# A change to a kernel

A Trainium2 kernel in raw Bass. Each change is traced through the code before it is run; then its result is given, and at the end why.

## The inputs

From the reference program:

~~~python
kernel_name = 'mk_adj_resnorm_d2_adj_r2_614c04'
~~~

The reference program's inputs, by name, type and shape:

~~~text
x: float32 [8, 1024, 128]
adj: float32 [1024, 1024]
L0_gnn_Theta1: float32 [640, 128]
L0_gnn_bias: float32 [128]
L1_gnn_W: float32 [128, 128]
L1_gnn_a_src: float32 [128, 1]
L1_gnn_a_dst: float32 [128, 1]
~~~

## The kernel

This version passes the check below. Parts that the changes do not touch are left out, as marked.

~~~python
from contextlib import ExitStack
import concourse.bass as bass
from concourse import mybir
F32, F32R, BF16, U8 = mybir.dt.float32, mybir.dt.float32r, mybir.dt.bfloat16, mybir.dt.uint8
ALU = mybir.AluOpType
ACT = mybir.ActivationFunctionType
P = 128
B, N, F = 8, 1024, 128
K = N // P
PAIR = 2
GROUPS = B // PAIR
SLOTS = 2 * K
STEPS = PAIR * K
RING = 8
HB, MB = 2, 3
BANK = 512
HW = F + 3
PVW = F + 1
# ... lines 19 to 29 stand in the diff
    def level(self, t, i):
        return (t - self.first) * (self.per * self.unit) + (i + 1) * self.unit
def wait(eng, signal, t, i, up=None):
    level = signal.level(t, i)
    if up is not None:
        if not isinstance(level, int):
            register = eng.alloc_register()
            eng.reg_mov(register, level)
            level = register
        eng.wait_ge(up, 1)
    eng.wait_ge(signal.sem, level)
    if up is not None and not isinstance(level, int):
        eng.free_register(level)
def chebyshev_then_attention(nc, x, xt, adj, adjt, theta, bias, w, wt, a_src, a_dst, ident_in, out):
    with ExitStack() as ctx:
        def sb(name, shape, dt=F32):
            return ctx.enter_context(nc.sbuf_tensor(name, shape, dt))
        def sem(name):
            return ctx.enter_context(nc.semaphore(name))
        a_hi = sb("a_hi", [P, K, N], F32R)
        a_lo = sb("a_lo", [P, K, N], F32R)
        neg = sb("neg", [P, K, N], BF16)
        mask_t = sb("mask_t", [P, K, N], U8)
        y_hi = sb("y_hi", [P, K, PAIR * F], F32R)
        y_lo = sb("y_lo", [P, K, PAIR * F], F32R)
        z_hi = sb("z_hi", [P, K, PAIR * F], F32R)
        z_lo = sb("z_lo", [P, K, PAIR * F], F32R)
        xt_sb = sb("xt_sb", [P, K, PAIR, P])
        xn = sb("xn", [P, PAIR, K, F])
        xres = sb("xres", [P, PAIR, K, F])
# ... lines 60 to 65 stand in the diff
        t0 = sb("t0", [P, F])
        w_aug = sb("w_aug", [P, F + 2])
        ones = sb("ones", [P, P], F32R)
        bias_r = sb("bias_r", [P, PAIR * F], F32R)
        minus_half = sb("minus_half", [P, 2 * K])
        stats1 = sb("stats1", [P, PAIR, 6])
        mv1 = sb("mv1", [P, K, PAIR, 2])
        rstd1 = sb("rstd1", [P, K, PAIR])
        nmr1 = sb("nmr1", [P, K, PAIR])
        stats2 = sb("stats2", [P, PAIR, K, 6])
        mv2 = sb("mv2", [P, PAIR, K, 2])
        rstd2 = sb("rstd2", [P, PAIR, K])
        nmr2 = sb("nmr2", [P, PAIR, K])
        d_col = sb("d_col", [P, PAIR, K])
        d02 = sb("d02", [P, PAIR, K])
        dmax = sb("dmax", [P, K])
        logit = sb("logit", [P, K])
        m_col = sb("m_col", [P, K])
        ab_col = sb("ab_col", [P, PAIR, 2, K])
        rsum = sb("rsum", [P, PAIR, K])
        hop_ps = ctx.enter_context(nc.psum_tensor("hop_ps", [P, HB, BANK], F32))
        misc_ps = ctx.enter_context(nc.psum_tensor("misc_ps", [P, MB, BANK], F32))
        pv_ps = ctx.enter_context(nc.psum_tensor("pv_ps", [P, PV_BANKS, BANK], F32))
        d_row = nc.dram_tensor("d_row", [PAIR, P, K], F32, kind="Internal").ap()
        ab_row = nc.dram_tensor("ab_row", [PAIR, P, 2, K], F32, kind="Internal").ap()
        consts_in, theta_in = sem("consts_in"), sem("theta_in")
        a_in = [sem(f"a_in{k}") for k in range(K)]
        at_in = [sem(f"at_in{k}") for k in range(K)]
        a_hi_done, a_lo_done, neg_done, mask_done = sem("a_hi_done"), sem("a_lo_done"), sem("neg_done"), sem("mask_done")
        theta_done, wa_mm, w_done, half_done, bias_done, dve_setup = (
            sem("theta_done"), sem("wa_mm"), sem("w_done"), sem("half_done"), sem("bias_done"), sem("dve_setup"))
        xt_in = [Signal(sem(f"xt_in{c}"), 1, 0, 16) for c in range(K)]
        x_in = Signal(sem("x_in"), 1, 0, 16)
        y_mm, y_hi_done, y_lo_done = (Signal(sem(s), K, 0) for s in ("y_mm", "y_hi_done", "y_lo_done"))
        hop_mm = Signal(sem("hop_mm"), SLOTS, 0)
# ... lines 101 to 130 stand in the diff
        @block.sync
        def _(sp):
            for k in range(K):
                sp.dma_start(ring[:, k, :], adj[:, k, :]).then_inc(a_in[k], 16)
            for dst, src in ((ident[:], ident_in), (w_aug[:, 0:F], w)):
                sp.dma_start(dst, src).then_inc(consts_in, 16)
            sp.dma_start(xres[:, 1, 0, :], wt).then_inc(consts_in, 16)
            sp.dma_start(xres[:, 1, 1, 0:1], a_src).then_inc(consts_in, 16)
            sp.dma_start(xres[:, 1, 1, 1:2], a_dst).then_inc(consts_in, 16)
            sp.dma_start(xres[0:1, 1, 2, :], bias).then_inc(consts_in, 16)
            sp.dma_start(xres[1:2, 1, 2, :], bias).then_inc(consts_in, 16)
            sp.dma_start(xn[:], x[0]).then_inc(x_in.sem, 16)
            for k in range(K):
                sp.wait_ge(a_hi_done, k + 1)
# ... lines 145 to 177 stand in the diff
            pool.wait_ge(half_done, 1)
            def rstd1_of(t, c):
                wait(pool, mv1_done, t, c, half_done)
                nc.gpsimd.tensor_scalar(rstd1[:, c, :], mv1[:, c, :, 1], EPS, 1.0, ALU.add, ALU.mult)
                nc.gpsimd.tensor_scalar(nmr1[:, c, :], mv1[:, c, :, 0], -1.0, 0.0, ALU.mult, ALU.add).then_inc(eps1_done.sem, 1)
                wait(pool, eps1_done, t, c)
                nc.gpsimd.tensor_tensor(rstd1[:, c, :], rstd1[:, c, :], minus_half[:, 0:PAIR], ALU.pow).then_inc(rstd1_done.sem, 1)
                wait(pool, rstd1_done, t, c)
                nc.gpsimd.tensor_tensor(nmr1[:, c, :], nmr1[:, c, :], rstd1[:, c, :], ALU.mult).then_inc(nmr1_done.sem, 1)
            def norm2_of(t, b):
                wait(pool, mv2_done, t, b, half_done)
                nc.gpsimd.tensor_scalar(rstd2[:, b], mv2[:, b, :, 1], EPS, 1.0, ALU.add, ALU.mult)
                nc.gpsimd.tensor_scalar(nmr2[:, b], mv2[:, b, :, 0], -1.0, 0.0, ALU.mult, ALU.add).then_inc(eps2_done.sem, 1)
                wait(pool, eps2_done, t, b)
                nc.gpsimd.tensor_tensor(rstd2[:, b], rstd2[:, b], minus_half[:, 0:K], ALU.pow).then_inc(rstd2_done.sem, 1)
                wait(pool, rstd2_done, t, b)
# ... lines 194 to 216 stand in the diff
            act.dma_start(xres[:, 0, 0:5, :], theta).then_inc(theta_in, 16)
            for c in range(K):
                act.dma_start(xt_sb[:, c], xt[0][:, c]).then_inc(xt_in[c].sem, 16)
            def split_a_hi(k):
                act.wait_ge(a_in[k], 16)
                nc.scalar.copy(a_hi[:, k, :], ring[:, k, :]).then_inc(a_hi_done, 1)
            for k in range(K // 2):
                split_a_hi(k)
            def copy_y_hi(t, c):
                wait(act, y_mm, t, c)
                if not (isinstance(t, int) and t == 0):
                    wait(act, hop_mm, t - 1, K - 1)
                nc.scalar.copy(y_hi[:, c, :], misc_ps[:, c % MB, 0:PAIR * F]).then_inc(y_hi_done.sem, 1)
            def copy_z_hi(t, c):
                wait(act, hop_mm, t, c)
                if not (isinstance(t, int) and t == 0):
                    wait(act, hop_mm, t - 1, SLOTS - 1)
                nc.scalar.copy(z_hi[:, c, :], hop_ps[:, c % HB, 0:PAIR * F]).then_inc(z_hi_done.sem, 1)
            def normalise0(t, c):
                wait(act, nmr1_done, t, c)
                for b in range(PAIR):
                    last = nc.scalar.activation(xn[:, b, c, :], xn[:, b, c, :], ACT.Identity,
# ... lines 239 to 252 stand in the diff
            def exp(t, s):
                wait(act, z_done, t, s)
                nc.scalar.activation(ring[:, s % RING, :], ring[:, s % RING, :], ACT.Exp).then_inc(exp_done.sem, 1)
            def elu_parts(t, b):
                wait(act, rsum_done, t, b)
                flat = rows_ab[:, b]
                for i in range(K):
                    src = pv_ps[:, i // PV_PER_BANK, (i % PV_PER_BANK) * PVW + 1:(i % PV_PER_BANK + 1) * PVW]
# ... lines 261 to 305 stand in the diff
        @block.tensor
        def _(pe):
            pe.wait_ge(consts_in, 16 * 7)
            nc.tensor.matmul(pv_ps[:, 0, 0:2], xres[:, 1, 0, :], xres[:, 1, 1, 0:2], start=True, stop=True).then_inc(wa_mm, 1)
            pe.wait_ge(theta_done, 3)
            def transpose_x(t, c, layer0):
                wait(pe, xn_done, t - 1, c)
                misc_free(pe, t, K + c, layer0)
                for b in range(PAIR):
                    mm = nc.tensor.transpose(misc_ps[:, (K + c) % MB, b * P:(b + 1) * P], xn[:, b, c, :], ident[:])
# ... lines 316 to 322 stand in the diff
                    mm = nc.tensor.matmul(misc_ps[:, (2 * K + i) % MB, e * 256:e * 256 + F + 2],
                                          ring[:, XT_TILE + b, k * P:(k + 1) * P], w_aug[:], start=True, stop=True)
                mm.then_inc(h_mm.sem, 1)
            def project_y(t, c):
                wait(pe, xt_in[c], t, 0)
                misc_free(pe, t, c, True)
                for b in range(PAIR):
                    mm = nc.tensor.matmul(misc_ps[:, c % MB, b * F:(b + 1) * F], xt_sb[:, c, b, :], t24[:],
                                          start=True, stop=True)
                mm.then_inc(y_mm.sem, 1)
            def hop(t, first, together):
                second = first >= K
                hi, lo = (z_hi, z_lo) if second else (y_hi, y_lo)
                th = t0 if second else t13
                prev = first - HB
                if prev >= K:
                    wait(pe, x1_done, t, prev - K)
                elif prev >= 0:
                    wait(pe, z_lo_done, t, prev)
                elif not (isinstance(t, int) and t == 0):
                    wait(pe, x1_done, t - 1, prev + K)
                for k in range(K):
                    if first % K == 0:
                        wait(pe, z_lo_done if second else y_lo_done, t, k)
                    if isinstance(t, int) and first == 0:
                        pe.wait_ge(a_hi_done, k + 1)
                        pe.wait_ge(a_lo_done, k + 1)
                    for slot in range(first, first + together):
                        c = slot % K
                        dst = hop_ps[:, slot % HB, 0:PAIR * F]
                        for n, (sta, mov) in enumerate(((a_hi, hi), (a_hi, lo), (a_lo, hi))):
                            last = k == K - 1 and n == 2
                            if last:
                                for b in range(PAIR):
                                    nc.tensor.matmul(dst[:, b * F:(b + 1) * F], xt_sb[:, c, b, :], th[:],
                                                     start=False, stop=False)
                                if second:
                                    nc.tensor.matmul(dst, ones[:], bias_r[:], start=False, stop=False)
                            mm = nc.tensor.matmul(dst, sta[:, k, c * P:(c + 1) * P], mov[:, k, :],
# ... lines 362 to 399 stand in the diff
            v = nc.vector
            chain = [0]
            def link(ins):
                chain[0] += 1
                ins.then_inc(dve_setup, 1)
                dve.wait_ge(dve_setup, chain[0])
            dve.wait_ge(theta_in, 16)
            th = xres[:, 0]
            link(v.tensor_tensor(t24[:], th[:, 2, :], th[:, 4, :], ALU.add))
            v.tensor_tensor(t0[:], th[:, 0, :], t24[:], ALU.subtract).then_inc(theta_done, 1)
            v.tensor_tensor(t13[:], th[:, 1, :], th[:, 3, :], ALU.add).then_inc(theta_done, 1)
            dve.wait_ge(theta_done, 2)
            v.tensor_scalar(t24[:], t24[:], 2.0, None, ALU.mult).then_inc(theta_done, 1)
            dve.wait_ge(consts_in, 16 * 7)
            link(v.memset(haug[:, :, :, 0:1], 1.0))
            link(v.memset(xres[:, 1, 3, :], 1.0))
            link(v.tensor_copy(ones[:], xres[:, 1, 3, :]))
            link(v.memset(xres[:, 1, 4, :], 0.0))
            link(v.tensor_copy(bias_r[:, 0:F], xres[:, 1, 4, :]))
            link(v.tensor_copy(bias_r[:, F:2 * F], xres[:, 1, 4, :]))
            two = slice(0, 2)
            link(v.tensor_copy(bias_r[two, 0:F], xres[two, 1, 2, :]))
            link(v.tensor_tensor(xres[two, 1, 3, :], xres[two, 1, 2, :], bias_r[two, 0:F].bitcast(F32), ALU.subtract))
            link(v.tensor_scalar(xres[two, 1, 4, :], bias_r[two, 0:F].bitcast(F32), ident[two, 0:1], None, ALU.mult))
            for b in range(PAIR):
                link(v.scalar_tensor_tensor(bias_r[two, b * F:(b + 1) * F], xres[two, 1, 3, :], ident[two, 1:2],
                                            xres[two, 1, 4, :], ALU.mult, ALU.add))
            def split_a_lo(k):
                dve.wait_ge(a_hi_done, k + 1)
                v.tensor_tensor(a_lo[:, k, :], ring[:, k, :], a_hi[:, k, :].bitcast(F32), ALU.subtract).then_inc(a_lo_done, 1)
            def neg_of(k):
                dve.wait_ge(a_lo_done, k + 1)
                link(v.tensor_scalar(neg[:, k, :], ring[:, k, :], 0.0, MASKED, ALU.is_le, ALU.mult))
                diag = ring[:, k, k * P:(k + 1) * P]
                link(v.tensor_tensor(diag, diag, ident[:], ALU.add))
                v.tensor_scalar(neg[:, k, k * P:(k + 1) * P], diag, 0.0, MASKED, ALU.is_le, ALU.mult).then_inc(neg_done, 1)
            def mask_of(k):
                dve.wait_ge(at_in[k], 16)
                link(v.tensor_scalar(mask_t[:, k, :], ring[:, k, :], 0.0, None, ALU.is_gt))
                diag = ring[:, k, k * P:(k + 1) * P]
                link(v.tensor_tensor(diag, diag, ident[:], ALU.add))
                v.tensor_scalar(mask_t[:, k, k * P:(k + 1) * P], diag, 0.0, None, ALU.is_gt).then_inc(mask_done, 1)
            def sub_y_lo(t, c):
                wait(dve, y_hi_done, t, c)
                v.tensor_tensor(y_lo[:, c, :], misc_ps[:, c % MB, 0:PAIR * F], y_hi[:, c, :].bitcast(F32),
                                ALU.subtract).then_inc(y_lo_done.sem, 1)
            def sub_z_lo(t, c):
                wait(dve, z_hi_done, t, c)
                v.tensor_tensor(z_lo[:, c, :], hop_ps[:, c % HB, 0:PAIR * F], z_hi[:, c, :].bitcast(F32),
                                ALU.subtract).then_inc(z_lo_done.sem, 1)
            def residual0(t, c):
                if c == 0:
                    wait(dve, x_in, t, 0)
                wait(dve, hop_mm, t, K + c)
                v.scalar_tensor_tensor(xn[:, :, c, :], hop_ps[:, c % HB, 0:PAIR * F].rearrange("p (b f) -> p b f", b=PAIR),
                                       0.0, xn[:, :, c, :], ALU.max, ALU.add).then_inc(x1_done.sem, 1)
                wait(dve, x1_done, t, c)
                for b in range(PAIR):
                    last = v.bn_stats(stats1[:, b, :], xn[:, b, c, :])
                last.then_inc(bn1_done.sem, 1)
                wait(dve, bn1_done, t, c, theta_done)
                for b in range(PAIR):
                    last = v.bn_aggr(mv1[:, c, b, :], stats1[:, b, :])
                last.then_inc(mv1_done.sem, 1)
            def d_columns(t, b):
                wait(dve, h_ev, t, (b + 1) * K // 2 - 1)
                v.tensor_copy(d_col[:, b, :], haug[:, b, :, F + 2])
                v.tensor_scalar(d02[:, b, :], haug[:, b, :, F + 2], ALPHA, None, ALU.mult).then_inc(d_ready.sem, 1)
# ... lines 468 to 474 stand in the diff
                wait(dve, max_done, t, b * K + k, theta_done)
            def ab_columns(t, b):
                s = haug[:, b, :, F + 1]
                v.tensor_tensor(logit[:], s, dmax[:], ALU.add).then_inc(logit_done.sem, 1)
                wait(dve, logit_done, t, b)
                v.scalar_tensor_tensor(m_col[:], logit[:], ALPHA, logit[:], ALU.mult, ALU.max).then_inc(m_done.sem, 1)
                wait(dve, m_done, t, b)
                v.tensor_tensor(ab_col[:, b, 0, :], s, m_col[:], ALU.subtract)
                v.scalar_tensor_tensor(ab_col[:, b, 1, :], s, ALPHA, m_col[:], ALU.mult, ALU.subtract).then_inc(ab_ready.sem, 1)
            def exponent(t, s):
                b, k = divmod(s, K)
                if k == 0:
                    wait(dve, ab_in[b], t, 0)
                wait(dve, t2_done, t, s)
                tile = ring[:, s % RING, :].rearrange("p (k q) -> p k q", k=K)
                v.scalar_tensor_tensor(tile, rows_ab[:, b].rearrange("p a n -> p (a n)").rearrange("p (q a k) -> p a k q", a=2, k=K)[:, 0],
                                       haug[:, b, k, F + 2:F + 3], tile, ALU.add, ALU.max).then_inc(z_done.sem, 1)
            def mask_p(t, s):
                wait(dve, exp_done, t, s)
                v.scalar_tensor_tensor(ring[:, s % RING, :], ring[:, s % RING, :], 1.0, mask_t[:, s % K, :],
                                       ALU.min, ALU.mult).then_inc(p_done.sem, 1)
            def row_sums(t, b):
                wait(dve, pv_mm, t, (b + 1) * K - 1)
                for bank in range(PV_BANKS):
                    lo, hi = bank * PV_PER_BANK, min(K, (bank + 1) * PV_PER_BANK)
                    last = v.reciprocal(rsum[:, b, lo:hi], pv_ps[:, bank, 0:(hi - lo - 1) * PVW + 1:PVW])
# ... lines 501 to 514 stand in the diff
                    last = v.bn_aggr(mv2[:, b, k, :], stats2[:, b, k, :])
# ... lines 516 to 556 stand in the diff
    import concourse.bacc as bacc
    from concourse.bass_utils import run_bass_kernel_spmd
    x, adj = np.asarray(inputs["x"]), np.asarray(inputs["adj"])
    theta, w = np.asarray(inputs["L0_gnn_Theta1"]), np.asarray(inputs["L1_gnn_W"])
    blocks = theta.shape[0] // F
    by_block = lambda a: a.reshape(P, K, P, K).transpose(0, 1, 3, 2).reshape(P, K, N)
    laid = {
        "x": x.reshape(GROUPS, PAIR, P, K, F).transpose(0, 2, 1, 3, 4),
        "xt": x.reshape(GROUPS, PAIR, P, K, F).transpose(0, 4, 3, 1, 2),
        "adj": by_block(adj),
        "adjt": by_block(adj.T),
        "theta": theta.reshape(blocks, F, F).transpose(1, 0, 2),
        "bias": np.asarray(inputs["L0_gnn_bias"]).reshape(1, F),
        "w": w,
        "wt": w.T,
        "a_src": np.asarray(inputs["L1_gnn_a_src"]),
        "a_dst": np.asarray(inputs["L1_gnn_a_dst"]),
        "ident_in": np.eye(P, dtype=np.float32),
    }
    laid = {name: np.ascontiguousarray(a) for name, a in laid.items()}
    nc = bacc.Bacc("TRN2", target_bir_lowering=False, num_devices=1)
    aps = {name: nc.dram_tensor(f"in_{name}", a.shape, mybir.dt.from_np(a.dtype), kind="ExternalInput").ap()
           for name, a in laid.items()}
    out = nc.dram_tensor("out_0", [GROUPS, P, PAIR, K, F], F32, kind="ExternalOutput").ap()
# ... lines 581 to 583 left out
    return got.reshape(GROUPS, P, PAIR, K, F).transpose(0, 2, 1, 3, 4).reshape(B, N, F)
~~~

## The check

Each version is built for the chip and then run in the instruction-level simulator with its race detector on. The run must end, and the outputs must be finite and agree with the reference within bounds. A version can fail by a data race, a semaphore race, a deadlock, NaN or inf, wrong values, a read of memory that it has not written, or a refusal by the build. The simulator fills memory that was never written with NaN and refuses most reads of bytes that still belong to an earlier tile.

## Change 1, to the kernel above

~~~diff
--- before.py
+++ after.py
@@ -19,11 +19,14 @@
 PV_PER_BANK = BANK // PVW
 PV_BANKS = -(-K // PV_PER_BANK)
 ALPHA, EPS, MASKED = 0.2, 1e-5, -1e30
-XT_TILE, D_TILE, JUNK_TILE = 3, 5, 7
-MAXES = {1: (0, (0, 1)), 2: (0, (2, 3)), 3: (0, (4, 5)), 4: (0, (6, 7)), 5: (1, (0, 1, 2)), 6: (1, (3, 4, 5)), 7: (1, (6, 7))}
-STEPS_IN = {slot: (2 * (slot - K), 2 * (slot - K) + 1) for slot in range(K, SLOTS)}
-PV_IN = {9: (0, 1), 10: (2, 3), 11: (4, 5), 12: (6, 7), 14: (8, 9, 10), 15: (11, 12, 13), SLOTS: (14, 15)}
-EPI_SLOT = 13
+XT_TILE, D_TILE = 0, 2
+LEFT = 12
+MAXES = {1: (0, (0, 1)), 2: (0, (2, 3)), 3: (0, (4, 5)), 5: (0, (6, 7)), 6: (1, (0, 1, 2)), 7: (1, (3, 4, 5)), 8: (1, (6, 7))}
+STEPS_IN = {8: (0,), 9: (1, 2), 10: (3, 4), 11: (5, 6), 12: (7, 8), 13: (9,), 14: (10,), 15: (11,)}
+PV_IN = {9: (0,), 10: (1, 2), 11: (3, 4), 12: (5, 6), 13: (7,), 15: (8, 9), SLOTS: (10, 11)}
+SUMS_SLOT = 14
+H1_SLOT = 2
+OLD_SUMS_SLOT, OLD_OUT_SLOT = 3, 4
 class Signal:
     def __init__(self, sem, per, first, unit=1):
         self.sem, self.per, self.first, self.unit = sem, per, first, unit
@@ -60,6 +63,7 @@
         haug = sb("haug", [P, PAIR, K, HW])
         rows_ab = sb("rows_ab", [P, PAIR, 2, N])
         ring = sb("ring", [P, RING, N])
+        junk = sb("junk", [P, N], BF16)
         ident = sb("ident", [P, P])
         t24 = sb("t24", [P, F])
         t13 = sb("t13", [P, F])
@@ -101,30 +105,32 @@
         z_hi_done, z_lo_done = (Signal(sem(s), K, 0) for s in ("z_hi_done", "z_lo_done"))
         x1_done, bn1_done, mv1_done, eps1_done, rstd1_done, nmr1_done, xn_done = (
             Signal(sem(s), K, 0) for s in ("x1_done", "bn1_done", "mv1_done", "eps1_done", "rstd1_done", "nmr1_done", "xn_done"))
-        tr_mm, xt_ev, h_mm, h_ev = (Signal(sem(s), K, 1) for s in ("tr_mm", "xt_ev", "h_mm", "h_ev"))
-        xres_in = Signal(sem("xres_in"), PAIR, 1, 16)
-        d_ready, ab_ready = (Signal(sem(s), PAIR, 1) for s in ("d_ready", "ab_ready"))
-        d_out, ab_out = (Signal(sem(s), PAIR, 1, 16) for s in ("d_out", "ab_out"))
-        d_in = [Signal(sem(f"d_in{b}"), 1, 1, 16) for b in range(PAIR)]
-        ab_in = [Signal(sem(f"ab_in{b}"), 1, 1, 16) for b in range(PAIR)]
-        max_done, logit_done, m_done = Signal(sem("max_done"), STEPS, 1), Signal(sem("logit_done"), PAIR, 1), Signal(sem("m_done"), PAIR, 1)
+        tr_mm, xt_ev, h_mm, h_ev = (Signal(sem(s), K, 0) for s in ("tr_mm", "xt_ev", "h_mm", "h_ev"))
+        xres_in = [Signal(sem(f"xres_in{b}"), 1, 0, 16) for b in range(PAIR)]
+        d_ready, ab_ready = (Signal(sem(s), PAIR, 0) for s in ("d_ready", "ab_ready"))
+        d_out, ab_out = (Signal(sem(s), PAIR, 0, 16) for s in ("d_out", "ab_out"))
+        d_in = [Signal(sem(f"d_in{b}"), 1, 0, 16) for b in range(PAIR)]
+        ab_in = [Signal(sem(f"ab_in{b}"), 1, 0, 16) for b in range(PAIR)]
+        max_done, logit_done, m_done = Signal(sem("max_done"), STEPS, 0), Signal(sem("logit_done"), PAIR, 0), Signal(sem("m_done"), PAIR, 0)
         t2_done, z_done, exp_done, p_done, pv_mm = (
-            Signal(sem(s), STEPS, 1) for s in ("t2_done", "z_done", "exp_done", "p_done", "pv_mm"))
+            Signal(sem(s), STEPS, 0) for s in ("t2_done", "z_done", "exp_done", "p_done", "pv_mm"))
         rsum_done, elu_done, w_sum, y_done, bn2_done, mv2_done, eps2_done, rstd2_done, nmr2_done, out_done = (
-            Signal(sem(s), PAIR, 1) for s in
+            Signal(sem(s), PAIR, 0) for s in
             ("rsum_done", "elu_done", "w_sum", "y_done", "bn2_done", "mv2_done", "eps2_done", "rstd2_done", "nmr2_done", "out_done"))
-        out_stored = Signal(sem("out_stored"), PAIR, 1, 16)
+        out_stored = [Signal(sem(f"out_stored{b}"), 1, 0, 16) for b in range(PAIR)]
         def passes(eng, one_pass):
-            one_pass(0, True, False)
-            with eng.Fori(1, GROUPS) as t:
-                one_pass(t, True, True)
-            one_pass(GROUPS, False, True)
+            one_pass(0, True, False, False)
+            one_pass(1, True, True, False)
+            with eng.Fori(2, GROUPS) as t:
+                one_pass(t, True, True, True)
+            one_pass(GROUPS, False, True, True)
+            one_pass(GROUPS + 1, False, False, True)
         def misc_free(eng, t, pos, layer0):
             prev = pos - MB
             if prev >= 2 * K:
-                wait(eng, h_ev, t, prev - 2 * K)
+                wait(eng, h_ev, t - 1, prev - 2 * K)
             elif prev >= K:
-                wait(eng, xt_ev, t, prev - K)
+                wait(eng, xt_ev, t - 1, prev - K)
             elif prev >= 0 and layer0:
                 wait(eng, y_lo_done, t, prev)
         block = ctx.enter_context(nc.Block())
@@ -145,33 +151,44 @@
                 sp.wait_ge(a_lo_done, k + 1)
                 sp.wait_ge(neg_done, k + 1)
                 sp.dma_start(ring[:, k, :], adjt[:, k, :]).then_inc(at_in[k], 16)
-            def one_pass(t, layer0, layer1):
-                if not layer1:
+            def d_to_all(u, b):
+                wait(sp, d_ready, u, b)
+                sp.dma_start(d_row[b], d_col[:, b, :]).then_inc(d_out.sem, 16)
+                wait(sp, d_out, u, b)
+                sp.dma_start(ring[:, D_TILE + b, :],
+                             d_row[b].rearrange("(o p) k -> o (p k)", o=1).broadcast_to([P, N])).then_inc(d_in[b].sem, 16)
+            def ab_to_all(u, b, old):
+                wait(sp, ab_ready, u, b)
+                sp.dma_start(ab_row[b], ab_col[:, b]).then_inc(ab_out.sem, 16)
+                if old:
+                    wait(sp, out_stored[b], u - 1, 0, theta_done)
+                wait(sp, ab_out, u, b)
+                sp.dma_start(rows_ab[:, b].rearrange("p a n -> p (a n)"),
+                             ab_row[b].rearrange("(o p) a k -> o (p a k)", o=1).broadcast_to([P, 2 * N])
+                             ).then_inc(ab_in[b].sem, 16)
+            def x_to_residual(u, b, old):
+                if old:
+                    wait(sp, y_done, u - 1, b, theta_done)
+                wait(sp, xn_done, u, K - 1)
+                sp.dma_start(xres[:, b], xn[:, b]).then_inc(xres_in[b].sem, 16)
+            def one_pass(t, layer0, new, old):
+                if not new:
                     return
-                for b in range(PAIR):
-                    wait(sp, d_ready, t, b)
-                    sp.dma_start(d_row[b], d_col[:, b, :]).then_inc(d_out.sem, 16)
-                    wait(sp, d_out, t, b)
-                    sp.dma_start(ring[:, D_TILE + b, :],
-                                 d_row[b].rearrange("(o p) k -> o (p k)", o=1).broadcast_to([P, N])).then_inc(d_in[b].sem, 16)
-                def rows_to_all(b):
-                    wait(sp, ab_ready, t, b)
-                    sp.dma_start(ab_row[b], ab_col[:, b]).then_inc(ab_out.sem, 16)
-                    wait(sp, ab_out, t, b)
-                    sp.dma_start(rows_ab[:, b].rearrange("p a n -> p (a n)"),
-                                 ab_row[b].rearrange("(o p) a k -> o (p a k)", o=1).broadcast_to([P, 2 * N])
-                                 ).then_inc(ab_in[b].sem, 16)
-                rows_to_all(0)
-                wait(sp, xn_done, t - 1, K - 1)
-                for b in range(PAIR):
-                    sp.dma_start(xres[:, b], xn[:, b]).then_inc(xres_in.sem, 16)
+                u = t - 1
+                d_to_all(u, 0)
+                x_to_residual(u, 0, old)
+                d_to_all(u, 1)
+                x_to_residual(u, 1, old)
+                ab_to_all(u, 0, old)
                 if layer0:
-                    wait(sp, xres_in, t, PAIR - 1, theta_done)
-                    wait(sp, tr_mm, t, K - 1)
+                    for b in range(PAIR):
+                        wait(sp, xres_in[b], u, 0, theta_done)
+                    wait(sp, tr_mm, u, K - 1)
                     sp.dma_start(xn[:], x[t]).then_inc(x_in.sem, 16)
-                rows_to_all(1)
-                wait(sp, out_stored, t, PAIR - 1, theta_done)
+                ab_to_all(u, 1, old)
             passes(sp, one_pass)
+            for b in range(PAIR):
+                wait(sp, out_stored[b], GROUPS - 1, 0)
         @block.gpsimd
         def _(pool):
             nc.gpsimd.memset(minus_half[:], -0.5).then_inc(half_done, 1)
@@ -194,23 +211,20 @@
                 nc.gpsimd.tensor_tensor(nmr2[:, b], nmr2[:, b], rstd2[:, b], ALU.mult).then_inc(nmr2_done.sem, 1)
                 wait(pool, nmr2_done, t, b, half_done)
                 for k in range(K):
-                    last = nc.gpsimd.tensor_scalar(xres[:, b, k, :], xres[:, b, k, :], rstd2[:, b, k:k + 1], nmr2[:, b, k:k + 1],
+                    y = rows_ab[:, b, 0, k * F:(k + 1) * F]
+                    last = nc.gpsimd.tensor_scalar(y, y, rstd2[:, b, k:k + 1], nmr2[:, b, k:k + 1],
                                                    ALU.mult, ALU.add)
                 last.then_inc(out_done.sem, 1)
-            def store(t, b):
                 wait(pool, out_done, t, b, half_done)
-                pool.dma_start(out[t - 1][:, b], xres[:, b]).then_inc(out_stored.sem, 16)
-            def one_pass(t, layer0, layer1):
-                for slot in range(SLOTS):
-                    if layer0 and slot >= K:
-                        rstd1_of(t, slot - K)
-                    if layer1 and slot == EPI_SLOT + 1:
-                        norm2_of(t, 0)
-                    if layer1 and slot == EPI_SLOT + 2:
-                        store(t, 0)
-                if layer1:
-                    norm2_of(t, 1)
-                    store(t, 1)
+                pool.dma_start(out[t][:, b], rows_ab[:, b, 0, :].rearrange("p (k f) -> p k f", k=K)).then_inc(out_stored[b].sem, 16)
+            def one_pass(t, layer0, new, old):
+                if old:
+                    norm2_of(t - 2, 1)
+                if layer0:
+                    for c in range(K):
+                        rstd1_of(t, c)
+                if new:
+                    norm2_of(t - 1, 0)
             passes(pool, one_pass)
         @block.scalar
         def _(act):
@@ -239,14 +253,18 @@
                                                 bias=nmr1[:, c, b:b + 1], scale=rstd1[:, c, b:b + 1])
                 last.then_inc(xn_done.sem, 1)
                 act.dma_start(xt_sb[:, c], xt[(t + 1) % GROUPS][:, c]).then_inc(xt_in[c].sem, 16)
-            def second_branch(t, s):
+            def second_branch(t, s, old=True):
                 b, k = divmod(s, K)
                 if k == 0:
                     wait(act, ab_in[b], t, 0)
-                if s == 0:
+                if s == XT_TILE + 1:
+                    wait(act, h_mm, t, K - 1)
+                elif s == D_TILE + 1:
                     wait(act, max_done, t, STEPS - 1)
-                if s >= RING:
+                elif s >= RING:
                     wait(act, pv_mm, t, s - RING)
+                elif s >= LEFT - RING and old:
+                    wait(act, pv_mm, t - 1, s + STEPS - RING)
                 nc.scalar.activation(ring[:, s % RING, :].rearrange("p (k q) -> p k q", k=K),
                                      rows_ab[:, b].rearrange("p a n -> p (a n)").rearrange("p (q a k) -> p a k q", a=2, k=K)[:, 1],
                                      ACT.Identity, bias=d02[:, b, k:k + 1], scale=1.0).then_inc(t2_done.sem, 1)
@@ -261,45 +279,67 @@
                     nc.scalar.activation(flat[:, 0, i * F:(i + 1) * F], src, ACT.Relu, scale=rsum[:, b, i:i + 1])
                     last = nc.scalar.activation(flat[:, 1, i * F:(i + 1) * F], src, ACT.Exp, scale=rsum[:, b, i:i + 1])
                 last.then_inc(elu_done.sem, 1)
-            def one_pass(t, layer0, layer1):
+            def copy_xt(u, c):
+                wait(act, tr_mm, u, c)
+                nc.scalar.copy(ring[:, XT_TILE:XT_TILE + PAIR, c * P:(c + 1) * P],
+                               misc_ps[:, (K + c) % MB, 0:PAIR * P].rearrange("p (b q) -> p b q", b=PAIR)).then_inc(xt_ev.sem, 1)
+            def copy_h(u, i):
+                b, half = divmod(i, K // 2)
+                wait(act, h_mm, u, i)
+                nc.scalar.copy(haug[:, b, 2 * half:2 * half + 2, 1:HW],
+                               misc_ps[:, (2 * K + i) % MB, :].rearrange("p (e n) -> p e n", e=2)[:, :, 0:F + 2]
+                               ).then_inc(h_ev.sem, 1)
+            def one_pass(t, layer0, new, old):
+                u, o = t - 1, t - 2
+                if old:
+                    second_branch(o, 13)
                 if layer0:
-                    for c in range(K):
+                    copy_y_hi(t, 0)
+                    copy_y_hi(t, 1)
+                if old:
+                    exp(o, 12)
+                if layer0:
+                    for c in range(2, K):
                         copy_y_hi(t, c)
-                        if not layer1 and c >= K // 2:
+                        if not new and c >= K // 2:
                             split_a_hi(c)
-                    if not layer1:
+                    if not new:
                         act.wait_ge(wa_mm, 1)
                         nc.scalar.copy(w_aug[:, F:F + 2], pv_ps[:, 0, 0:2]).then_inc(w_done, 1)
-                if layer1:
+                if old:
+                    second_branch(o, 14)
+                if new:
                     for c in range(K):
-                        wait(act, tr_mm, t, c)
-                        nc.scalar.copy(ring[:, XT_TILE:XT_TILE + PAIR, c * P:(c + 1) * P],
-                                       misc_ps[:, (K + c) % MB, 0:PAIR * P].rearrange("p (b q) -> p b q", b=PAIR)
-                                       ).then_inc(xt_ev.sem, 1)
-                    for i in range(K):
-                        b, half = divmod(i, K // 2)
-                        wait(act, h_mm, t, i)
-                        nc.scalar.copy(haug[:, b, 2 * half:2 * half + 2, 1:HW],
-                                       misc_ps[:, (2 * K + i) % MB, :].rearrange("p (e n) -> p e n", e=2)[:, :, 0:F + 2]
-                                       ).then_inc(h_ev.sem, 1)
+                        copy_xt(u, c)
+                if old:
+                    exp(o, 13)
+                if new:
+                    for i in range(K // 2):
+                        copy_h(u, i)
+                if old:
+                    second_branch(o, 15)
+                    exp(o, 14)
+                    exp(o, 15)
                 for slot in range(SLOTS):
-                    if layer1:
-                        if slot == EPI_SLOT:
-                            elu_parts(t, 0)
-                        for s in STEPS_IN.get(slot, []):
-                            if s == 0:
-                                second_branch(t, 0)
-                            if s + 1 < STEPS:
-                                second_branch(t, s + 1)
-                            exp(t, s)
+                    if new and slot == H1_SLOT:
+                        for i in range(K // 2, K):
+                            copy_h(u, i)
                     if layer0 and slot < K:
                         copy_z_hi(t, slot)
+                    if old and slot == OLD_SUMS_SLOT:
+                        elu_parts(o, 1)
+                    if new:
+                        if slot == SUMS_SLOT:
+                            elu_parts(u, 0)
+                        for s in STEPS_IN.get(slot, ()):
+                            if s == 0:
+                                second_branch(u, 0, old)
+                            second_branch(u, s + 1, old)
+                            exp(u, s)
                     if layer0 and slot > K:
                         normalise0(t, slot - K - 1)
                 if layer0:
                     normalise0(t, K - 1)
-                if layer1:
-                    elu_parts(t, 1)
             passes(act, one_pass)
             for c in range(K):
                 wait(act, xt_in[c], GROUPS, 0)
@@ -316,7 +356,7 @@
                 mm.then_inc(tr_mm.sem, 1)
             def project_h(t, i):
                 b, half = divmod(i, K // 2)
-                wait(pe, xt_ev, t, 2 * half + 1)
+                wait(pe, xt_ev, t - 1, 2 * half + 1)
                 misc_free(pe, t, 2 * K + i, True)
                 for e in range(2):
                     k = 2 * half + e
@@ -362,38 +402,49 @@
                                                   start=(k == 0 and n == 0), stop=last)
                         if k == K - 1:
                             mm.then_inc(hop_mm.sem, 1)
-            def pv(t, s):
+            def pv(t, s, old=True):
                 b, k = divmod(s, K)
                 wait(pe, p_done, t, s)
                 if s == K:
                     wait(pe, elu_done, t, 0)
+                if s == 0 and old:
+                    wait(pe, elu_done, t - 1, 1)
                 for i in range(K):
                     bank, at = divmod(i, PV_PER_BANK)
                     mm = nc.tensor.matmul(pv_ps[:, bank, at * PVW:(at + 1) * PVW],
                                           ring[:, s % RING, i * P:(i + 1) * P], haug[:, b, k, 0:PVW],
                                           start=(k == 0 and at == 0), stop=(k == K - 1), skip_group_check=True)
                 mm.then_inc(pv_mm.sem, 1)
-            def one_pass(t, layer0, layer1):
+            def one_pass(t, layer0, new, old):
+                u, o = t - 1, t - 2
                 if layer0:
                     for c in range(K):
                         project_y(t, c)
-                if layer1:
+                if new:
                     pe.wait_ge(w_done, 1)
                     for c in range(K):
                         transpose_x(t, c, layer0)
-                    for i in range(K):
+                    for i in range(K // 2):
                         project_h(t, i)
+                if old:
+                    pv(o, 12)
+                    pv(o, 13)
                 for slot in range(SLOTS):
-                    if layer0 and not layer1 and slot == 0:
+                    if new and slot == H1_SLOT:
+                        for i in range(K // 2, K):
+                            project_h(t, i)
+                    if layer0 and not new and slot == 0:
                         hop(t, 0, HB)
-                    elif layer0 and (layer1 or slot >= HB):
+                    elif layer0 and (new or slot >= HB):
                         hop(t, slot, 1)
-                    if layer1:
-                        for s in PV_IN.get(slot, []):
-                            pv(t, s)
-                if layer1:
+                    if old and slot < 2:
+                        pv(o, 14 + slot)
+                    if new:
+                        for s in PV_IN.get(slot, ()):
+                            pv(u, s, old)
+                if new:
                     for s in PV_IN[SLOTS]:
-                        pv(t, s)
+                        pv(u, s)
             passes(pe, one_pass)
         @block.vector
         def _(dve):
@@ -468,7 +519,7 @@
             def masked_max(t, b, k):
                 if k == 0:
                     wait(dve, d_in[b], t, 0, theta_done)
-                v.tensor_tensor_reduce(ring[:, JUNK_TILE, :].rearrange("p (k q) -> p k q", k=K),
+                v.tensor_tensor_reduce(junk[:].rearrange("p (k q) -> p k q", k=K),
                                        neg[:, k, :].rearrange("p (k q) -> p k q", k=K),
                                        ring[:, D_TILE + b, :].rearrange("p (q k) -> p k q", k=K),
                                        1.0, 4 * MASKED, ALU.add, ALU.max, dmax[:, k:k + 1]).then_inc(max_done.sem, 1)
@@ -501,14 +552,14 @@
                 last.then_inc(rsum_done.sem, 1)
             def residual1(t, b):
                 wait(dve, elu_done, t, b)
-                wait(dve, xres_in, t, PAIR - 1)
-                y = xres[:, b].rearrange("p k f -> p (k f)")
-                v.scalar_tensor_tensor(y, rows_ab[:, b, 1, :], 1.0, y, ALU.min, ALU.add).then_inc(w_sum.sem, 1)
+                wait(dve, xres_in[b], t, 0)
+                x1, relu, e = xres[:, b].rearrange("p k f -> p (k f)"), rows_ab[:, b, 0, :], rows_ab[:, b, 1, :]
+                v.scalar_tensor_tensor(e, e, 1.0, x1, ALU.min, ALU.add).then_inc(w_sum.sem, 1)
                 wait(dve, w_sum, t, b)
-                v.scalar_tensor_tensor(y, rows_ab[:, b, 0, :], -1.0, y, ALU.add, ALU.add).then_inc(y_done.sem, 1)
+                v.scalar_tensor_tensor(relu, relu, -1.0, e, ALU.add, ALU.add).then_inc(y_done.sem, 1)
                 wait(dve, y_done, t, b)
                 for k in range(K):
-                    last = v.bn_stats(stats2[:, b, k, :], xres[:, b, k, :])
+                    last = v.bn_stats(stats2[:, b, k, :], rows_ab[:, b, 0, k * F:(k + 1) * F])
                 last.then_inc(bn2_done.sem, 1)
                 wait(dve, bn2_done, t, b, theta_done)
                 for k in range(K):
@@ -516,41 +567,57 @@
                 last.then_inc(mv2_done.sem, 1)
             for k in range(K // 2):
                 split_a_lo(k)
-            def one_pass(t, layer0, layer1):
+            def one_pass(t, layer0, new, old):
+                u, o = t - 1, t - 2
+                if old:
+                    exponent(o, 12)
                 if layer0:
                     for c in range(K):
                         sub_y_lo(t, c)
-                        if not layer1 and c >= K // 2:
+                        if not new and c >= K // 2:
                             split_a_lo(c)
-                if layer1:
-                    for b in range(PAIR):
-                        d_columns(t, b)
+                if old:
+                    mask_p(o, 12)
+                    exponent(o, 13)
+                if new:
+                    d_columns(u, 0)
+                if old:
+                    mask_p(o, 13)
+                    exponent(o, 14)
+                    mask_p(o, 14)
+                    exponent(o, 15)
                 for slot in range(SLOTS):
                     if layer0 and slot < K:
                         sub_z_lo(t, slot)
-                    if layer0 and not layer1:
+                    if layer0 and not new:
                         (neg_of if slot < K else mask_of)(slot % K)
-                    if layer1:
+                    if old:
+                        if slot == 0:
+                            mask_p(o, 15)
+                        if slot == OLD_SUMS_SLOT:
+                            row_sums(o, 1)
+                        if slot == OLD_OUT_SLOT:
+                            residual1(o, 1)
+                    if new:
+                        if slot == H1_SLOT + 1:
+                            d_columns(u, 1)
                         if slot in MAXES:
                             b, blocks = MAXES[slot]
                             for k in blocks:
-                                masked_max(t, b, k)
+                                masked_max(u, b, k)
                             if blocks[-1] == K - 1:
-                                ab_columns(t, b)
-                        if slot == EPI_SLOT:
-                            row_sums(t, 0)
-                        for s in STEPS_IN.get(slot, []):
-                            exponent(t, s)
+                                ab_columns(u, b)
+                        if slot == SUMS_SLOT:
+                            row_sums(u, 0)
+                        for s in STEPS_IN.get(slot, ()):
+                            exponent(u, s)
                             if s:
-                                mask_p(t, s - 1)
-                        if slot == EPI_SLOT + 1:
-                            residual1(t, 0)
+                                mask_p(u, s - 1)
                     if layer0 and slot >= K:
                         residual0(t, slot - K)
-                if layer1:
-                    mask_p(t, STEPS - 1)
-                    row_sums(t, 1)
-                    residual1(t, 1)
+                if new:
+                    mask_p(u, LEFT - 1)
+                    residual1(u, 0)
             passes(dve, one_pass)
 def kernel(**inputs):
     import numpy as np
~~~

### Trace

**Step 1. The hunks, in order.**
- Constants: XT tiles move to ring 0 and 1, D tiles to 2 and 3. `LEFT = 12`; steps 12 to 15 move to the next pass.
- `junk`: new bf16 SBUF buffer.
- Signals: second-layer `first` goes from 1 to 0; `xres_in` and `out_stored` become one per b; `passes` runs 0, 1, loop 2..3, 4, 5.
- SP: helpers, new order, waits on `out_stored[b]` and `y_done`.
- Pool: `norm2_of` normalises `rows_ab[:, b, 0]` and stores from it.
- ACT: new waits in `second_branch`; copies interleaved with the old steps.
- PE: `project_h` split 4 and 4; `pv` waits on the old `elu_done`.
- DVE: `masked_max` writes `junk`; `residual1` works in `rows_ab`; new order.

**Step 2. Space.** Bytes per partition: `a_hi`, `a_lo` 65536; `neg` 16384; `mask_t` 8192; four y/z 32768; `xt_sb`, `xn`, `xres` 24576; `rows_ab` 16384; `ring` 32768. These sum to 196608. `haug` 8384, `junk` 2048, ident and three thetas 2048, `w_aug` 520, `ones` 512, `bias_r` 1024, and small columns 64+48+128+64+64+384+128+128+128+96+128+64 = 1424. The total is 212568. The Trainium skill's SBUF page gives about 208 KiB usable, about 212,800, so about 230 bytes remain. Rounding `w_aug` and `stats1` up to 32 bytes costs 40. It fits, narrowly. PSUM stays at 2+3+3 = 8 banks.

**Step 3. Levels.** With `first` 0, group u gives `u*per + i + 1`. Are all callers on u? `misc_free` uses `t - 1` for `h_ev` and `xt_ev`; `project_h` uses `t - 1`; the rest receive u or o. Increment order for `y_done` is (0,0) in pass 1, (0,1) then (1,0) in pass 2, ending with (3,1) in pass 5: monotone. `t2_done` on ACT runs 0..12, then 13, 14, 15 in the next pass: monotone. `z_done`, `exp_done` and `p_done` run 0..11, then 12..15 in the next pass: monotone.

**Step 4. Ring 0 and 1.** Can `copy_xt(u, c)` overwrite tiles that `pv(o, 8)` and `pv(o, 9)` still read? Those precede the transposes on PE, and `copy_xt` waits `tr_mm`; matmuls complete in program order by the Trainium skill's TensorE page. In pass 1 the earlier reader is `mask_of`; ACT has already passed `normalise0(0, 7)`, which depends on DVE after mask 7. Closed.

Step 0 writes tile 0 with no explicit wait on `h_mm`. It waits `ab_in[0]`, which follows `ab_ready(u,0)`, the maxes, `d_columns(u,0)` and `h_ev(u,3)`; tile 0 is read only by i = 0..3. Step 1 waits `h_mm` 7.

**Step 5. Ring 2 and 3.** Step 2 overwrites the D row of b = 0, with no wait of its own. Is that a race? `ab_ready(u,0)` follows all maxes of b = 0, and ACT has passed `ab_in[0]`. Step 3 waits `max_done` 15. The D DMA into tile 2 follows `d_ready(u,0)`, hence `h_mm(u,3)`, hence `pv(o,10)` and `pv(o,11)` on PE. No race here.

**Step 6. Ring 4 to 7.** Step 4 of u waits `pv_mm` of `t - 1` at 4+16-8 = 12, and step 7 at 15. Step 12 waits `pv_mm(u,4)`, issued in slot 11. Old step 13 waits 5. In pass 1 the old contents are mask inputs, whose readers precede `ab_ready` on DVE.

**Step 7. Head of a middle pass, t = 2, for deadlock.** DVE begins with `exponent(o,12)`; its `t2_done` came from ACT slot 15, `second_branch(u, 12)`. ACT does step 13, y 0 and 1, `exp(12)`, y 2..7; DVE does all `sub_y_lo`, then `mask_p(12)`, `exponent(13)`, `d_columns(u,0)`. The last needs `copy_h` 3, after ACT `exp(13)`, whose z is already produced. PE issues h 0..3 before `pv(12)`, so `h_ev` 3 does not need those pv. Then 14 and 15 alternate and finish. PE slot 1 `pv(15)` needs DVE slot 0 `mask_p(15)`, which needs ACT `exp(15)` before its slots. No cycle.

**Step 8. Slots.** Slot 2: PE h 4..7, ACT copies before `copy_z_hi(2)`. Slot 3: DVE `row_sums(o,1)` needs `pv(15)`, already issued in slot 1; ACT `elu_parts(o,1)` follows. Slot 5 gives `ab_ready(u,0)`, slot 8 the second. Slot 9: `pv(0)` needs `mask_p(0)`, in DVE slot 9 before its residual; `hop(9)` precedes it on PE. Slot 12: ACT step 8 waits `pv_mm(0)`, from slot 9. Slot 14: `row_sums(u,0)` needs `pv(7)`, PE slot 13, whose `mask_p(7)` sits in DVE slot 12. PE slot 15 `pv(8)` waits `elu_done(u,0)` from ACT slot 14. Pass 5 runs only steps 13..15 and the epilogue of group 3.

SP: `x_to_residual(u,1)` waits `y_done(o,1)`, DVE slot 4, before `ab_to_all(u,0)`, first needed in slot 8. The x load needs only `xres_in` and `tr_mm`, and is needed at `residual0` in slot 8. Pool `norm2_of(o,1)` finishes from DVE slot 4, before rstd work of slot 8. All advance.

**Step 9. `rows_ab`.** The DMA of group u overwrites the store source: `wait(sp, out_stored[b], u - 1, 0, theta_done)` closes it. `elu_parts` overwrites the rows after `rsum_done`, which follows every exponent of that b through `p_done` and `pv`. `residual1` writes `e`, waits `w_sum`, writes `relu`, waits `y_done`; the sum is min(exp,1) + x1 + relu - 1, as before. Pool reads after `mv2_done`, and its DMA waits `out_done`. `mv2[:, b]` rewriting is ordered through `out_stored`, `ab_in` and `elu_done`.

**Step 10. `haug`, `pv_ps`, misc banks.** `copy_h(u,4..7)` writes `haug[:, 1]` after PE `pv(o,15)`, which follows the last DVE exponent. `d02[:, 1]` is rewritten after DVE has waited `t2_done(o,15)`. `pv(u,0)` waits `elu_done(o,1)`, and `pv(8)` waits `elu_done(u,0)`, so neither bank reader meets a write. `project_y` 0..2 have no `misc_free` wait; banks 0..2 last held h 5..7, and the preceding pass's `hop(4)` waited `z_lo_done(2)`, after ACT slot 2's copies.

**Step 11. xres and DRAM rows.** The xres DMA waits `y_done(o,b)`, and DVE waits `xres_in[b]`, one transfer per semaphore in flight. `d_out` and `ab_out` transfers are awaited singly. `d_row` and `ab_row` are rewritten after DVE has waited the previous `d_in` and `ab_in`. The final two `out_stored` waits cover every store.

**Step 12. `junk` dtype.** The output is bf16, but the maximum goes to `dmax`, which is F32. `junk` is never read, and each max is awaited through `max_done`. Would rounding matter? The Trainium skill states FP32 internal computation for VectorE; it does not say whether the accumulator is taken before the output cast. A small doubt remains.

**Step 13. Weighing.** No certain fault is met. The riskiest new accesses are ring 0 and 2 written by steps 0 and 2 without their own waits, closed by `wait(act, ab_in[b], t, 0)`. Residual doubts are the margin of about 230 bytes, the bf16 scratch output and register demand of the extra runtime levels. The forecast is a pass.

Verdict before the run: it passes the check (chance of passing: 80 in 100).

### Result

The version passed the check.

## Why change 1 passed

A near version failed with a semaphore race:

~~~text
SemaphoreRace: Pool (I-434) increments semaphore 181:out_stored from 16 to 32 and is not ordered after SP (I-185)'s wait for it >= 16, which can be met by Pool (I-390) (incremented it to 16) and also by this update: on hardware the wait may pass after either.
~~~

From that version to this one:

~~~diff
--- before.py
+++ after.py
@@ -107,5 +107,5 @@
             Signal(sem(s), K, 0) for s in ("x1_done", "bn1_done", "mv1_done", "eps1_done", "rstd1_done", "nmr1_done", "xn_done"))
         tr_mm, xt_ev, h_mm, h_ev = (Signal(sem(s), K, 0) for s in ("tr_mm", "xt_ev", "h_mm", "h_ev"))
-        xres_in = Signal(sem("xres_in"), PAIR, 0, 16)
+        xres_in = [Signal(sem(f"xres_in{b}"), 1, 0, 16) for b in range(PAIR)]
         d_ready, ab_ready = (Signal(sem(s), PAIR, 0) for s in ("d_ready", "ab_ready"))
         d_out, ab_out = (Signal(sem(s), PAIR, 0, 16) for s in ("d_out", "ab_out"))
@@ -118,5 +118,5 @@
             Signal(sem(s), PAIR, 0) for s in
             ("rsum_done", "elu_done", "w_sum", "y_done", "bn2_done", "mv2_done", "eps2_done", "rstd2_done", "nmr2_done", "out_done"))
-        out_stored = Signal(sem("out_stored"), PAIR, 0, 16)
+        out_stored = [Signal(sem(f"out_stored{b}"), 1, 0, 16) for b in range(PAIR)]
         def passes(eng, one_pass):
             one_pass(0, True, False, False)
@@ -162,5 +162,5 @@
                 sp.dma_start(ab_row[b], ab_col[:, b]).then_inc(ab_out.sem, 16)
                 if old:
-                    wait(sp, out_stored, u - 1, b, theta_done)
+                    wait(sp, out_stored[b], u - 1, 0, theta_done)
                 wait(sp, ab_out, u, b)
                 sp.dma_start(rows_ab[:, b].rearrange("p a n -> p (a n)"),
@@ -171,5 +171,5 @@
                     wait(sp, y_done, u - 1, b, theta_done)
                 wait(sp, xn_done, u, K - 1)
-                sp.dma_start(xres[:, b], xn[:, b]).then_inc(xres_in.sem, 16)
+                sp.dma_start(xres[:, b], xn[:, b]).then_inc(xres_in[b].sem, 16)
             def one_pass(t, layer0, new, old):
                 if not new:
@@ -182,10 +182,12 @@
                 ab_to_all(u, 0, old)
                 if layer0:
-                    wait(sp, xres_in, u, PAIR - 1, theta_done)
+                    for b in range(PAIR):
+                        wait(sp, xres_in[b], u, 0, theta_done)
                     wait(sp, tr_mm, u, K - 1)
                     sp.dma_start(xn[:], x[t]).then_inc(x_in.sem, 16)
                 ab_to_all(u, 1, old)
             passes(sp, one_pass)
-            wait(sp, out_stored, GROUPS - 1, PAIR - 1)
+            for b in range(PAIR):
+                wait(sp, out_stored[b], GROUPS - 1, 0)
         @block.gpsimd
         def _(pool):
@@ -215,5 +217,5 @@
                 last.then_inc(out_done.sem, 1)
                 wait(pool, out_done, t, b, half_done)
-                pool.dma_start(out[t][:, b], rows_ab[:, b, 0, :].rearrange("p (k f) -> p k f", k=K)).then_inc(out_stored.sem, 16)
+                pool.dma_start(out[t][:, b], rows_ab[:, b, 0, :].rearrange("p (k f) -> p k f", k=K)).then_inc(out_stored[b].sem, 16)
             def one_pass(t, layer0, new, old):
                 if old:
@@ -551,5 +553,5 @@
             def residual1(t, b):
                 wait(dve, elu_done, t, b)
-                wait(dve, xres_in, t, b)
+                wait(dve, xres_in[b], t, 0)
                 x1, relu, e = xres[:, b].rearrange("p k f -> p (k f)"), rows_ab[:, b, 0, :], rows_ab[:, b, 1, :]
                 v.scalar_tensor_tensor(e, e, 1.0, x1, ALU.min, ALU.add).then_inc(w_sum.sem, 1)
~~~

The easiest place to break was the completion count of the output stores. Change 1 delays group o's second store to the next pass, where SP waits separately for each b before overwriting `rows_ab[:, b]`.

In the near version both stores raised one `out_stored`. SP's wait for group 0, b = 0 has level 16. The message says Pool I-390 raises it to 16 and Pool I-434 then raises it to 32, unordered after that wait. I-390 and I-434 are likely the stores of b = 0 and b = 1. The rule, from the message: a wait must not be reachable by another increment that is ordered neither after it nor after the increments it counts. The Trainium skill's DMA page agrees: two DMAs in flight on one semaphore can fill each other's count, so it asks for one semaphore per in-flight slot.

Here `out_stored[b]` counts only stores of its own b, and `wait(sp, out_stored[b], u - 1, 0, theta_done)` precedes the `rows_ab` DMA. The next store of that b depends on that DMA through `ab_in[b]`, the exponents, `residual1` and `norm2_of`, so its increment follows the wait.

`xres_in[b]` receives the same split: SP issues both residual copies without awaiting the first. Whether the shared `xres_in` alone would be reported is not run.

On a chip. No chip run of this version is shown, and a pass in the simulator leaves that open.

The trace in hindsight. Steps 9 and 11 decided it. Step 9 closes the overwrite with the `out_stored[b]` wait, but does not ask which increments could meet that wait. Step 11 puts "one transfer per semaphore in flight" on `xres_in[b]` only, so the near version's fault was reached in part.

Step 8 is false: "Pass 5 runs only steps 13..15 and the epilogue". With `old` true, pass 5 also runs `exponent(o, 12)`, `exp(o, 12)`, `mask_p(o, 12)` and `pv(o, 12)`; of step 12 only `second_branch` ran earlier. Step 8's "The x load needs only `xres_in` and `tr_mm`" is also too narrow: SP issues that load after `ab_to_all(u, 0, old)`, so it also stands behind the waits there on `ab_ready(u, 0)`, `out_stored[0]` and `ab_out`, none of which needs DVE slot 8. The order still advances.

The recounted 212568 bytes and the spare of about 230 stand. The pass settles the space, register and bf16 `junk` doubts for the build and simulator only.

To carry over. When a change splits a joint wait on DMA completions into waits per buffer, check that the next increment of each semaphore, another buffer's included, depends on the earlier wait or on the increments which that wait counts.
